# A change to a kernel

A Trainium2 kernel in raw Bass. Each change is traced through the code before it is run; then its result is given, and at the end why.

## The inputs

From the reference program:

~~~python
kernel_name = 'mk_seq_postln_d1_jaxref_r8_e1e9b4'
~~~

The reference program's inputs, by name, type and shape:

~~~text
L0_attn_hidden_states: float32 [4, 1024, 256]
L0_attn_wq: float32 [256, 256]
L0_attn_wk: float32 [256, 64]
L0_attn_wv: float32 [256, 64]
L0_attn_wo: float32 [256, 256]
L0_ffn_gate_w: int32 [1024, 256]
L0_ffn_gate_scale: float32 [1024]
L0_ffn_up_w: int32 [1024, 256]
L0_ffn_up_scale: float32 [1024]
L0_ffn_down_w: int32 [256, 1024]
L0_ffn_down_scale: float32 [256]
~~~

## The kernel

This version passes the check below. Parts that the changes do not touch are left out, as marked.

~~~python
from contextlib import ExitStack
import concourse.bass as bass
from concourse import mybir
B, S, E = 4, 1024, 256
T = B * S
H, HKV, D = 16, 4, 16
G = H // HKV
I = 1024
ZERO_POINT = 128.0
EPS = 1e-5
P = 128
CH = 512
KE = E // P
KI = I // P
HALF = D // 2
PAIRS = B * HKV // 2
UNITS = 2
# ... lines 18 to 20 left out
GROUPS = 2
GROUP = P // GROUPS
ROWS = COMBOS * D
Q_LOADS = 16 * GROUPS * 2
K_LOADS = 16 * GROUPS * COMBOS
# ... lines 26 to 39 left out
BLOCKS = 2 * B
# ... lines 41 to 43 left out
HALVES = UNITS * QH
# ... lines 45 to 49 left out
WEIGHTS_AT = 5
# ... lines 51 to 54 left out
TT = CH // P
# ... lines 56 to 61 left out
def layer(nc, x, xT, wq, wkv, wo, gate_w, gate_scale, up_w, up_scale, down_w, down_scale,
          cos, sin_q, cos_k, sin_k, identity, out):
    ctx = ExitStack()
    with ctx:
        def sb(name, shape, dt=fp32, scope=ctx):
            return scope.enter_context(nc.sbuf_tensor(name, shape, dt))
        def sem(name):
            return ctx.enter_context(nc.semaphore(name))
        q_parts = nc.dram_tensor("q_parts", (B * H, D, 2, S), fp32).ap()
# ... lines 71 to 75 left out
        wo_sb = sb("wo_sb", [P, KE, E])
        wo_h, wo_l = sb("wo_h", [P, KE, E], f32r), sb("wo_l", [P, KE, E], f32r)
# ... lines 78 to 89 left out
        x_in = [attn[:, m, :].rearrange("p (k c) -> p k c", k=KE) for m in range(BLOCKS)]
        wq_sb, wkv_sb = sb("wq_sb", [P, KE, E], fp32, one), sb("wkv_sb", [P, KE, 2 * HKV * D], fp32, one)
# ... lines 92 to 97 left out
        high = [sb(f"high{c}", [P, CH], f32r, one) for c in range(4)]
        low = [sb(f"low{c}", [P, CH], f32r, one) for c in range(4)]
        one.close()
        gate_h, gate_l = sb("gate_h", [P, KE, I], f32r), sb("gate_l", [P, KE, I], f32r)
        up_h, up_l = sb("up_h", [P, KE, I], f32r), sb("up_l", [P, KE, I], f32r)
        down_h, down_l = sb("down_h", [P, KI, E], f32r), sb("down_l", [P, KI, E], f32r)
        sums = sb("sums", [P, PER])
        inv_sums = sb("inv_sums", [P, PER])
        inv_rows = sb("inv_rows", [P, S])
        wait_carrier, table_carrier = sb("wait_carrier", [P, 1]), sb("table_carrier", [P, 1])
        low_max, low_row = sb("low_max", [P, 3]), sb("low_row", [1, 3 * P])
        any_low, no_low = sb("any_low", [1, 1]), sb("no_low", [1, 1], i32)
        pv_sb = [sb(f"pv_sb{c}", [P, CH]) for c in range(QH)]
        stats = sb("stats", [P, TT, 6])
        mean_var = sb("mean_var", [P, TT, 2])
        var_eps = sb("var_eps", [P, TT])
        rstd = sb("rstd", [P, TT])
        minus_mean, offset = sb("minus_mean", [P, TT]), sb("offset", [P, TT])
        attn_l = [sb(f"attn_l{c}", [P, KE, CH], f32r) for c in range(2)]
        two = ExitStack()
        w_raw = sb("w_raw", [P, I], i32, two)
        w_f = sb("w_f", [P, I], fp32, two)
        above = [sb(f"above{c}", [P, CH], fp32, two) for c in range(2)]
        k_max = [sb(f"k_max{s}", [P, S + CH], f32r, two) for s in range(UNITS)]
        q_sb = [sb(f"q_sb{k}", [P, G // GROUPS, CH], f32r, two) for k in range(HALVES)]
        k_sb = [sb(f"k_sb{s}", [P, S], f32r, two) for s in range(UNITS)]
        probs = [sb(f"probs{c}", [P, G, CH], fp32, two) for c in range(2)]
        block_max = [sb(f"block_max{c}", [P, G * QT * SLOTS], fp32, two) for c in range(2)]
        row_max = [sb(f"row_max{c}", [P, G * QT], fp32, two) for c in range(2)]
        shift_rows = [sb(f"shift_rows{c}", [P, SHIFT, G * QT], f32r, two) for c in range(2)]
        shift = [sb(f"shift{c}", [P, SQ], fp32, two) for c in range(2)]
        two.close()
        three = ExitStack()
        attn_h = [sb(f"attn_h{c}", [P, KE, CH], f32r, three) for c in range(2)]
        x_res = [sb(f"x_res{c}", [P, TT, E], fp32, three) for c in range(2)]
        x1T_h, x1T_l = [sb("x1T_h0", [P, KE, CH], f32r, three)], [sb("x1T_l0", [P, KE, CH], f32r, three)]
        x1 = [sb(f"x1_{c}", [P, TT, E], fp32, three) for c in range(2)]
        stats2 = sb("stats2", [P, TT, 6], fp32, three)
        mean_var2 = sb("mean_var2", [P, TT, 2], fp32, three)
        var_eps2 = sb("var_eps2", [P, TT], fp32, three)
        rstd2 = sb("rstd2", [P, TT], fp32, three)
        minus_mean2, offset2 = sb("minus_mean2", [P, TT], fp32, three), sb("offset2", [P, TT], fp32, three)
        x1T_h.append(sb("x1T_h1", [P, KE, CH], f32r, three))
        x1T_l.append(sb("x1T_l1", [P, KE, CH], f32r, three))
        silu = [sb(f"silu{c}", [P, CH], fp32, three) for c in range(2)]
        hid = [sb(f"hid{c}", [P, CH], fp32, three) for c in range(2)]
        hid_h, hid_l = sb("hid_h", [P, KI, CH], f32r, three), sb("hid_l", [P, KI, CH], f32r, three)
        y = [v_all[:, TT * c:TT * (c + 1)].rearrange("p u t d -> p u (t d)") for c in range(2)]
        three.close()
        pair_bank = [ctx.enter_context(nc.psum_tensor(f"pair_bank{c}", [P, 2, CH], fp32)) for c in range(2)]
        ring_bank = [ctx.enter_context(nc.psum_tensor(f"ring_bank{c}", [P, CH], fp32)) for c in range(BANKS)]
        pv_bank = ctx.enter_context(nc.psum_tensor("pv_bank", [P, CH], fp32))
        sum_bank = [pv_bank, ring_bank[2]]
        q_bank = [pair_bank[0][:, 0, :], pair_bank[0][:, 1, :]]
        early_banks = [ring_bank[0][:], ring_bank[1][:], pair_bank[1][:, 1, :], pair_bank[1][:, 0, :]]
        k_bank, v_bank = ring_bank[2], pv_bank
        def q_bank_of(m, j):
            return pv_bank[:] if (m, j) == (BLOCKS - 1, 1) else q_bank[j]
        wq_loaded, wkv_loaded, k_tables_loaded = sem("wq_loaded"), sem("wkv_loaded"), sem("k_tables_loaded")
# ... lines 157 to 162 stand in the diff
        stored = [sem(f"stored{c}") for c in range(4)]
        k_parts_ready, k_rot_ready, k_hi_ready, k_lo_ready = (sem(n) for n in ("k_parts_ready", "k_rot_ready", "k_hi_ready", "k_lo_ready"))
        k_rows_ready, k_cos_ready, k_sin_ready, k_swapped, k_half_loaded = (sem(n) for n in ("k_rows_ready", "k_cos_ready", "k_sin_ready", "k_swapped", "k_half_loaded"))
        k_gap_ready = sem("k_gap_ready")
        k_stored = [sem(f"k_stored{b}") for b in range(B)]
        signs_ready, gap_h_ready, gap_l_ready, gap_stored = (sem(n) for n in ("signs_ready", "gap_h_ready", "gap_l_ready", "gap_stored"))
        memsets, cleared, warm_ready = sem("memsets"), sem("cleared"), sem("warm_ready")
        q_loaded = [sem(f"q_loaded{k}") for k in range(HALVES)]
        kmax_loaded = [sem(f"kmax_loaded{s}") for s in range(UNITS)]
        kv_loaded = [sem(f"kv_loaded{s}") for s in range(UNITS)]
        shift_loaded = [sem(f"shift_loaded{k}") for k in range(HALVES)]
        scores_ready, probs_ready, pv_done = sem("scores_ready"), sem("probs_ready"), sem("pv_done")
        above_ready = sem("above_ready")
        ring_ready, ring_used, row_max_ready = sem("ring_ready"), sem("ring_used"), sem("row_max_ready")
        shift_h_ready, shift_l_ready, shift_ready = sem("shift_h_ready"), sem("shift_l_ready"), sem("shift_ready")
        pv_copied = sem("pv_copied")
        attn_stored = [sem(f"attn_stored{c}") for c in range(QH)]
        sums_loaded, inv_ready, inv_stored, inv_loaded, norm_done = (sem(n) for n in ("sums_loaded", "inv_ready", "inv_stored", "inv_loaded", "norm_done"))
        raw_loaded, w_cast, w_high, w_split = sem("raw_loaded"), sem("w_cast"), sem("w_high"), sem("w_split")
        low_ready, low_loaded, any_low_ready, no_low_ready = sem("low_ready"), sem("low_loaded"), sem("any_low_ready"), sem("no_low_ready")
        wo_h_ready, wo_split, attn_h_ready = sem("wo_h_ready"), sem("wo_split"), sem("attn_h_ready")
        attn_in_ready, res_loaded = sem("attn_in_ready"), [sem(f"res_loaded{c}") for c in range(2)]
        wo_ready, res_added, stats_ready, mv_ready = sem("wo_ready"), sem("res_added"), sem("stats_ready"), sem("mv_ready")
        offset_ready, offset2_ready = sem("offset_ready"), sem("offset2_ready")
        eps_added, rstd_ready, x1_ready = sem("eps_added"), sem("rstd_ready"), sem("x1_ready")
        x1T_ready, x1T_h_ready, x1T_l_ready = sem("x1T_ready"), sem("x1T_h_ready"), sem("x1T_l_ready")
        gu_ready, silu_ready, hid_ready, hid_h_ready, hid_l_ready = sem("gu_ready"), sem("silu_ready"), sem("hid_ready"), sem("hid_h_ready"), sem("hid_l_ready")
        down_ready, scaled, sum_ready = sem("down_ready"), sem("scaled"), sem("sum_ready")
        stats2_ready, mv2_ready, eps2_added, rstd2_ready, y_ready = sem("stats2_ready"), sem("mv2_ready"), sem("eps2_added"), sem("rstd2_ready"), sem("y_ready")
        out_stored = [sem(f"out_stored{c}") for c in range(2)]
        tail_sum, tail_stats, tail_mv, tail_eps = ([sem(f"{n}{h}") for h in range(2)] for n in ("tail_sum", "tail_stats", "tail_mv", "tail_eps"))
        tail_rstd, tail_offset, tail_y = ([sem(f"{n}{h}") for h in range(2)] for n in ("tail_rstd", "tail_offset", "tail_y"))
        tail_last = sem("tail_last")
        last_gu, last_silu, last_hid, last_hid_h, last_hid_l = ([sem(f"{n}{h}") for h in range(2)] for n in ("last_gu", "last_silu", "last_hid", "last_hid_h", "last_hid_l"))
        xT_v = xT.rearrange("(k p) t -> p k t", p=P)
        x_v = x.rearrange("(c t p) e -> c p t e", p=P, t=TT)
        out_v = out.rearrange("(c t p) e -> c p t e", p=P, t=TT)
        def paired(half, t, r):
            return KT * half + t < LEAD or (r == 0 and t in MIXED)
        def divided(half, t, e):
            return KT * half + t >= LEAD and t not in MIXED and e == 1
        def blocks(half, t):
            return [(r, (2 if paired(half, t, r) else 0) if i == 0 else 1) for i in range(2) for r in range(GROUPS)]
        readers, places = [], {}
        def place(key, reader):
            places[key] = len(readers)
            readers.append(reader)
        def step(i):
            half, t = divmod(i // 2, KT)
            return [(half, 4 * t + 2 * (i % 2) + r) for r in range(GROUPS)]
        early = {(n, h): [] for n in range(BLOCKS) for h in range(HOOKS)}
        for b in range(B):
            if b == 0:
                early[2 * b + 2, 0].append(("gap", b))
            early[2 * b + 1, 3].append(("v", b))
        for i in range(2 * LEAD):
            early[divmod(FIRST_STEP + i // 2 * (BLOCKS * HOOKS - FIRST_STEP) // LEAD, HOOKS)].extend(step(i))
        for n in range(BLOCKS):
            for h in range(HOOKS):
                for key in early[n, h]:
                    place(key, key[0] if key[0] in ("v", "gap") else ("above" if blocks(key[0], key[1] // 4)[key[1] % 4][1] == 2 else "max"))
        early_entries = len(readers)
        def maxima_at(g):
            half, t = divmod(g + LEAD, KT)
            return (half, t) if half < HALVES * PAIRS else None
        def shift_at(g):
            n, t = divmod(g, KT)
            return n + 1 if t == HIGH_AT and n + 1 < HALVES * PAIRS else None
        def loop_entries(g):
            if not maxima_at(g):
                return []
            half, t = maxima_at(g)
            if t in MIXED:
                ahead, u = maxima_at(g + 1)
                return [(ahead, 4 * u + 1)] + [(half, 4 * t + e) for e in range(4)]
            return [(half, MAXES + t)] + [(half, 4 * t + e) for e in (0, 3, 2)]
        for g in range(HALVES * PAIRS * KT):
            for key in loop_entries(g):
                half, e = key
                place(key, "above" if e < MAXES and blocks(half, e // 4)[e % 4][1] == 2 else "max")
        ring_taken = {"max": (ring_used, 1), "above": (above_ready, 1), "v": (v_used, 2), "gap": (gap_l_ready, 1)}
        def taken(pos):
            done, each_time = ring_taken[readers[pos]]
            return done, each_time * readers[:pos + 1].count(readers[pos])
        def taken_through(key):
            return ring_used, readers[:places[key] + 1].count("max")
        def bank_index(pos):
            return pos % EARLY_BANKS if pos < early_entries else (0, 1, EARLY_BANKS)[pos % BANKS]
        def bank_of(key):
            return (early_banks + [ring_bank[BANKS - 1][:]])[bank_index(places[key])]
        def last_in(index, pos):
            return max((p for p in range(max(pos - BANKS - EARLY_BANKS, 0), pos) if bank_index(p) == index), default=None)
        last_reader = {}
        for (half, e), pos in places.items():
            if readers[pos] == "above":
                last_reader[taken(pos)[1]] = taken(places[half, e + GROUPS])
        def max_pair(t):
            return t % QT, t // QT
        def each(n, body):
            for i in range(n):
                body(i, i == 0, i == n - 1)
        def load_q(pair, k, queue):
            s, qh = k // QH, k % QH
            for r in range(GROUPS):
                head = (UNITS * pair + s) * G + 2 * r
                src = q_parts[head:head + 2, :, :, qh * CH:(qh + 1) * CH]
                row = r * GROUP
                queue.dma_start(q_sb[k][row:row + 2 * D].bitcast(fp32), src.rearrange("j r c t -> (r c) j t")).then_inc(q_loaded[k], 16)
                queue.dma_start(q_sb[k][row + 2 * D:row + ROWS].bitcast(fp32), src[:, :, 0].rearrange("j r t -> r j t")).then_inc(q_loaded[k], 16)
        def write_shift(k, o, b, queue):
# ... lines 273 to 286 stand in the diff
            def load_kv(pair, s):
                load_k(k_sb, pair, s, kv_loaded, sp)
            def load_x(m):
                sp.dma_start(x_in[m], xT_v[:, :, m * CH:(m + 1) * CH]).then_inc(x_loaded[m], 16)
            def load_q_tables(c):
# ... lines 292 to 299 stand in the diff
            for dst, src in ((cosk_sb, cos_k), (sink_sb, sin_k)):
                sp.dma_start(dst[:], src).then_inc(k_tables_loaded, 16)
            load_q_tables(1)
            sp.dma_start(ident[:], identity).then_inc(ident_loaded, 16)
            for m in range(2, X_AHEAD):
                load_x(m)
            def load_shift(pair, k):
                sp.wait_ge(shift_ready, HALVES * pair + k + 1)
                for o in range(1 if pair or k else SHIFT):
                    for b in range(P // SQ):
                        write_shift(k, o, b, sp)
            def first_queries():
# ... lines 312 to 322 stand in the diff
                cols = slice(c * CH, (c + 1) * CH)
                for part, buf, ready, count in [((0, high, hi_ready, 2 * m + j + 1), (1, low, lo_ready[j], m + 1))[q] for q in parts]:
                    sp.wait_ge(ready, count)
                    dst = q_parts[H * b:H * (b + 1), j * HALF:(j + 1) * HALF, part, cols]
                    sp.dma_start(dst, buf[slot][:].bitcast(fp32)).then_inc(stored[slot], 16)
            def store_k(b):
                for part, buf, ready in ((0, high_k, k_hi_ready), (1, low_k, k_lo_ready)):
                    sp.wait_ge(ready, b + 1)
                    sp.dma_start(k_parts[b, part, 0:QH].rearrange("c r t -> (c r) t"), buf[:].bitcast(fp32)).then_inc(k_stored[b], 16)
            def store_gap(b, parts=(0, 1)):
                for part, buf, ready in [((0, gap_h, gap_h_ready), (1, gap_l, gap_l_ready))[q] for q in parts]:
                    sp.wait_ge(ready, b + 1)
                    sp.dma_start(k_parts[b, part, QH], buf[:].bitcast(fp32)).then_inc(gap_stored, 16)
            def projections(b, first, last):
                for c in range(2):
                    m = 2 * b + c
                    if m == 0:
                        for part in range(2):
                            store_q(m, 0, (part,))
                            store_q(m, 1, (part,))
                    elif m == 1:
                        store_k(0)
                        store_gap(0, (0,))
# ... lines 346 to 353 stand in the diff
                    else:
                        if last and c == 1:
                            load_q(0, HALVES - 1, sp)
                            load_kv(0, 1)
                        store_q(m, 0)
                        store_q(m, 1)
                    if m == 2:
                        load_kv(0, 0)
                    if m == 3:
                        for slot in range(2, 4):
                            sp.wait_ge(stored[slot], 16 * 2)
                        load_q(0, 1, sp)
                    if m == 4:
                        load_k(k_max, 0, 1, kmax_loaded, sp)
                    if m == 5:
                        load_q(0, QH, sp)
                        load_shift(0, 0)
            def swap_strips(b):
                sp.wait_ge(k_sin_ready, b)
                sp.wait_ge(k_rot_ready, b)
                step = HKV * HALF
                for at in range(0, P, 2 * step):
                    for to, src in ((at, at + step), (at + step, at)):
                        sp.dma_start(k_by_sin[to:to + step, :], k_turn[src:src + step, :]).then_inc(k_swapped, 16)
            def bring_half(b):
                sp.wait_ge(k_rot_ready, b + 1)
                sp.dma_start(k_half[:], rotated_k[HKV * D:P, :]).then_inc(k_half_loaded, 16)
            each(B, projections)
            swap_strips(1)
            def load_scales():
                for dst, src in ((wo_sb, wo.rearrange("(k p) n -> p k n", p=P)), (gate_s, gate_scale),
                                 (up_s, up_scale), (down_s, down_scale)):
                    sp.dma_start(dst[:], src).then_inc(weights_loaded, 16)
            def store_pv(pair, k):
                s, qh = k // QH, k % QH
                cols = slice(qh * CH, (qh + 1) * CH)
                sp.wait_ge(pv_copied, HALVES * pair + k + 1)
                for j in range(G):
                    rows = slice(s * 64 + j * D, s * 64 + (j + 1) * D)
                    sp.dma_start(attn[rows, pair, cols], pv_sb[qh][32 * j:32 * j + D, :]).then_inc(attn_stored[qh], 16)
                sp.dma_start(sums_d[s * G:(s + 1) * G, cols], pv_sb[qh][D::2 * D, :]).then_inc(attn_stored[qh], 16)
            def load_sums(pair):
                for c in range(QH):
                    sp.wait_ge(attn_stored[c], 2 * STORES * pair + 2 * STORES)
                sp.dma_start(sums[:], sums_d.rearrange("h (i u) -> (h i) u", u=PER)).then_inc(sums_loaded, 16)
            def spread_inverses(pair):
                sp.wait_ge(inv_ready, pair + 1)
                if not (isinstance(pair, int) and pair == 0):
                    sp.wait_ge(norm_done, pair)
                sp.dma_start(inv_d.rearrange("h (i u) -> (h i) u", u=PER), inv_sums[:]).then_inc(inv_stored, 16)
                sp.wait_ge(inv_stored, 16 * pair + 16)
                for h in range(UNITS * G):
                    sp.dma_start(inv_rows[h * D:(h + 1) * D, :], inv_d[h:h + 1].broadcast_to([D, S])).then_inc(inv_loaded, 16)
            for slot in range(4):
                sp.wait_ge(stored[slot], 16 * 2 * B)
            sp.wait_ge(v_used, 2 * B)
            def attention(p, first, last):
                for k in range(HALVES):
                    n = HALVES * p + k
                    if not (first and k == 0):
# ... lines 414 to 456 left out
                    if k % QH == 0 and not last:
                        sp.wait_ge(*taken_through((n + 1, LAST_MAX)))
                        if k == 0 and p % 2:
                            sp.wait_ge(k_stored[(p + 1) // 2], 16 * 2)
                            sp.wait_ge(gap_stored, 16 * 2 * ((p + 1) // 2 + 1))
                        load_k(k_max, p + 1, k // QH, kmax_loaded, sp)
# ... lines 463 to 487 left out
        def _(pool):
# ... lines 489 to 491 left out
            for s in range(UNITS):
                for r in range(GROUPS):
# ... lines 494 to 530 left out
            def high_of_k(b):
                after_turn(b)
                pool.wait_ge(k_rot_ready, b + 1)
                pool.wait_ge(k_stored[b - 1], 16 * 2)
# ... lines 535 to 538 left out
            def gap_of(b):
                pool.wait_ge(k_half_loaded, 16 * b)
                pool.tensor_tensor(k_half[:], rotated_k[0:HKV * D, :], k_half[:], ALU.subtract).then_inc(k_gap_ready, 1)
                pool.wait_ge(gap_stored, 16 * 2 * b)
# ... lines 543 to 564 left out
            for b in range(B):
                pool.wait_ge(k_stored[b], 16 * 2)
            pool.wait_ge(gap_stored, 16 * 2 * B)
# ... lines 568 to 573 left out
            for n, (w, w_h, w_l) in enumerate(((gate_w, gate_h, gate_l), (up_w, up_h, up_l), (down_w, down_h, down_l))):
                flat_h, flat_l = (t[:].rearrange("p k n -> p (k n)") for t in (w_h, w_l))
                rows = w.shape[0] // 2
                for half in range(2):
# ... lines 578 to 581 left out
                    done, k = divmod(WEIGHTS_AT + i, HALVES)
                    pool.wait_ge(shift_loaded[k], SHIFTS * (done + 1))
# ... lines 584 to 613 left out
            def rsqrt(m, ve, r, mm, off, added, done, used, off_done):
# ... lines 615 to 617 left out
                pool.tensor_tensor(r[:], ve[:], neg_half[:], ALU.pow).then_inc(done, 1)
                pool.wait_ge(done, m + 1)
# ... lines 620 to 624 left out
            for pair in range(1, PAIRS - 1):
                if pair == PAIRS - 2:
                    for c in range(2):
                        after_turn(HALVES * pair + 3 + c)
                        for k in range(KE):
                            bring_attn(c, c, k)
                after_turn(HALVES * (pair + 1) + 2)
                normalize(pair)
            rsqrt1(0)
            def ffn(b, first, last):
                for c in range(2):
                    m = 2 * b + c
                    for it in range(KI):
# ... lines 638 to 647 left out
                        if it < KE and not last:
# ... lines 649 to 670 left out
        def _(dve):
# ... lines 672 to 675 left out
            def rotary_q(m, j):
# ... lines 677 to 684 left out
                for dst, table in products if j == 0 else products[::-1]:
                    dve.tensor_tensor(dst[:], src, table[:, cols], ALU.mult).then_inc(parts_ready, 1)
# ... lines 687 to 710 left out
            def take_max(half, e):
# ... lines 712 to 717 left out
                col = ((GROUPS * r + i) * QT + qt) * SLOTS + (QH if e >= MAXES else kind)
                if paired(half, t, r):
                    sem_above, count = taken(places[half, e - GROUPS])
# ... lines 721 to 804 left out
            def invert(pair, done):
                dve.wait_ge(sums_loaded, 16 * done)
                if not (isinstance(done, int) and done == 1):
                    dve.wait_ge(inv_stored, 16 * (done - 1))
# ... lines 809 to 838 left out
            def split_x1T(m, c):
                for k in range(KE):
# ... lines 841 to 867 left out
            for k in range(KE):
# ... lines 869 to 913 left out
                dve.wait_ge(tail_stats[h], 2)
                dve.memset(wait_carrier[:], 0.0)
                for t in (2 * h, 2 * h + 1):
                    dve.bn_aggr(mean_var2[:, t, :], stats2[:, t, :]).then_inc(tail_mv[h], 1)
                part = slice(2 * h, 2 * h + 2)
                dve.wait_ge(tail_mv[h], 2)
                if h == 0:
                    dve.wait_ge(y_ready, TT * (2 * B - 1))
                dve.tensor_scalar(minus_mean2[:, part], mean_var2[:, part, 0], -1.0, None, ALU.mult).then_inc(tail_eps[h], 1)
                dve.tensor_scalar(var_eps2[:, part], mean_var2[:, part, 1], EPS, None, ALU.add).then_inc(tail_eps[h], 1)
            dve.wait_ge(scaled, TT * 2 * B)
            dve.tensor_tensor(y[1][:, 0:2, :], y[1][:, 0:2, :], x1[1][:, 0:2, :], ALU.add).then_inc(tail_sum[0], 1)
            tail_moments(0)
            tail_moments(1)
            dve.wait_ge(tail_offset[1], 1)
            dve.tensor_scalar(y[1][:, TT - 1, :], y[1][:, TT - 1, :], rstd2[:, TT - 1:TT], offset2[:, TT - 1:TT], ALU.mult, ALU.add).then_inc(tail_last, 1)
        @block.scalar
        def _(act):
            def high_part(m, j):
                b, c = divmod(m, 2)
                slot = 2 * c + j
                act.wait_ge(rot_ready, 2 * m + j + 1)
                if b:
                    act.wait_ge(stored[slot], 16 * 2 * b)
                act.activation(high[slot][:], rotated[j][:], ACT.Copy).then_inc(hi_ready, 1)
            def high_of_k():
                act.wait_ge(k_rot_ready, 1)
                act.activation(high_k[:], rotated_k[:], ACT.Copy).then_inc(k_hi_ready, 1)
            def copy_k_rows(b):
                act.wait_ge(proj_ready, 3 * (2 * b + 1) + 1)
                act.activation(k_rows[b - 1][:], k_bank[:], ACT.Copy).then_inc(k_rows_ready, 1)
            def copy_v_rows(b):
                act.wait_ge(proj_ready, 3 * (2 * b + 1) + 1)
                if b > 1:
                    act.wait_ge(ring_ready, places["v", b - 2] + 1)
                act.activation(v_rows[b % 2][:], v_bank[:], ACT.Copy).then_inc(v_rows_ready, 1)
            def take_v(b):
                act.wait_ge(memsets, 1)
                act.wait_ge(ring_ready, places["v", b] + 1)
                rows = bank_of(("v", b)).rearrange("p (t c h d) -> p t c h d", t=TT, c=2, h=HKV)
                for c in range(2):
                    dst = v_all[:, HKV * b:HKV * (b + 1), c * TT:(c + 1) * TT, 0:D].rearrange("p h t d -> p t h d")
                    act.activation(dst, rows[:, :, 1 - c], ACT.Copy).then_inc(v_used, 1)
            def gap_high():
                act.wait_ge(ring_ready, places["gap", 0] + 1)
                act.activation(gap_h[:], bank_of(("gap", 0))[0:HKV * D, :], ACT.Copy).then_inc(gap_h_ready, 1)
            def difference(half, t, entries=(0, 1)):
                for e in entries:
                    r, kind = blocks(half, t)[e]
                    if kind == 2:
                        key = (half, 4 * t + e)
                        act.wait_ge(ring_ready, places[key] + 1)
                        count = taken(places[key])[1]
                        if count > 2:
                            act.wait_ge(*last_reader[count - 2])
                        act.activation(above[(count - 1) % 2][:], bank_of(key), ACT.Relu).then_inc(above_ready, 1)
            def early_takes(n, h):
                for key in early[n, h]:
                    if key[0] == "v":
# ... lines 973 to 978 stand in the diff
                    high_of_k()
                early_takes(m, 0)
                if m == 2:
                    gap_high()
                if m:
                    high_part(m - 1, 0)
                early_takes(m, 1)
                if c:
                    if b:
                        copy_k_rows(b)
                    copy_v_rows(b)
# ... lines 990 to 995 stand in the diff
                for k in range(KE):
                    act.wait_ge(x1T_ready, 2 * m + k + 1)
                    act.activation(x1T_h[c][:, k, :], ring_bank[k][:], ACT.Copy).then_inc(x1T_h_ready, 1)
            def copy_pv(n, k, guard):
                act.wait_ge(pv_done, 8 * n + 8)
                if guard is not None:
                    act.wait_ge(*guard)
                act.activation(pv_sb[k % QH][:], pv_bank[:], ACT.Copy).then_inc(pv_copied, 1)
            def attention(p, first, last):
                for k in range(HALVES):
                    n = HALVES * p + k
                    for t in range(KT):
                        g = KT * n + t
                        if maxima_at(g) and g:
                            difference(*maxima_at(g))
                        for pr in range(2):
                            act.wait_ge(scores_ready, 2 * g + pr + 1)
                            if pr == 0 and not (first and k == 0 and t < 2):
                                act.wait_ge(pv_done, g - 1)
                            act.activation(probs[t % 2][:, 2 * pr:2 * pr + 2, :], pair_bank[pr][:], ACT.Exp, scale=D ** -0.5).then_inc(probs_ready, 1)
                            if (g, pr) == (0, 0):
                                difference(*maxima_at(g))
                            if (g, pr) == (2, 1):
                                high_part(BLOCKS - 1, 0)
                            if (g, pr) == (3, 1):
                                high_part(BLOCKS - 1, 1)
                            if n + 1 < HALVES * PAIRS:
                                if (t, pr) == (LOW_AT, 1):
                                    act.wait_ge(shift_ready, n + 2)
                                    write_shift((n + 1) % HALVES, 1, 0, act)
                                if (t, pr) == (LOW_AT + 1, 0):
                                    write_shift((n + 1) % HALVES, 1, 1, act)
                                if (t, pr) == (LOW_AT + 1, 1):
                                    write_shift((n + 1) % HALVES, 1, 2, act)
                                    write_shift((n + 1) % HALVES, 1, 3, act)
                        if t == 0 and not (first and k == 0):
                            prev = (k - 1) % HALVES
                            guard = None if first and k < 3 else (attn_stored[prev % QH], 2 * STORES * p + (STORES * ((k - 1) // QH) if k else -STORES))
                            copy_pv(n - 1, prev, guard)
            def apply_norm(m, src, dst, r, off, ready, done):
                act.wait_ge(ready, m + 1)
                for t in range(TT):
                    act.activation(dst[:, t, :], src[:, t, :], ACT.Identity, bias=off[:, t:t + 1], scale=r[:, t:t + 1]).then_inc(done, 1)
            def norm1_apply(m, c):
                if m > 1:
                    act.wait_ge(sum_ready, m - 1)
                apply_norm(m, x_res[c], x1[c], rstd, offset, offset_ready, x1_ready)
            def norm2_apply(m, c):
                apply_norm(m, y[c], y[c], rstd2, offset2, offset2_ready, y_ready)
            each(PAIRS, attention)
            act.wait_ge(weights_loaded, 16 * 4)
            act.activation(table_carrier[:], neg_half[:, 0:1], ACT.Silu)
            copy_pv(HALVES * PAIRS - 1, HALVES - 1, (attn_stored[(HALVES - 1) % QH], 2 * STORES * PAIRS - STORES))
            def hid_high(n, it):
                act.wait_ge(hid_ready, n + 1)
                act.activation(hid_h[:, it, :], hid[it % 2][:], ACT.Copy).then_inc(hid_h_ready, 1)
            def ffn(b, first, last):
                for c in range(2):
                    m = 2 * b + c
# ... lines 1055 to 1085 left out
        def _(pe):
# ... lines 1087 to 1097 left out
            def max_block(half, e):
# ... lines 1099 to 1101 left out
                qt, i = max_pair(t)
                r, kind = blocks(half, t)[which]
                rows = slice(r * GROUP, r * GROUP + ROWS)
                first, last = (WIDE, CH) if e >= MAXES else (0, WIDE if divided(half, t, which) else CH)
                pe.matmul(bank[:, 0:last - first], q_sb[k][rows, i, qt * P:(qt + 1) * P], k_max[k // QH][rows, kind * CH + first:kind * CH + last],
                          start=True, stop=True).then_inc(ring_ready, 1)
            def max_loaded(half):
                k = half % HALVES
                pe.wait_ge(q_loaded[k], Q_LOADS * (half // HALVES + 1))
                if k % QH == 0:
                    pe.wait_ge(kmax_loaded[k // QH], K_LOADS * (half // HALVES + 1))
            def transpose_v(b):
                pe.wait_ge(v_rows_ready, b + 1)
                bank = free_bank(("v", b))
                for t in range(TT):
                    ins = pe.transpose(bank[:, t * P:(t + 1) * P], v_rows[b % 2][:, t * P:(t + 1) * P], ident[:])
                ins.then_inc(ring_ready, 1)
            def early_work(n, h):
                for key in early[n, h]:
                    if key[0] == "v":
                        pe.wait_ge(ident_loaded, 16)
                        transpose_v(key[1])
                    elif key[0] == "gap":
                        make_gap()
                    else:
                        if key[1] == 0:
                            max_loaded(key[0])
                        max_block(*key)
            def project_q(m, j, k):
                i = 2 * m + j
                if k == 0 and i == 0:
                    pe.wait_ge(wq_loaded, 16)
                if k == 0 and (m, j) == (BLOCKS - 1, 1):
                    pe.wait_ge(v_rows_ready, B)
                elif k == 0 and i >= 2:
                    before, which = divmod(i - 2, 2)
                    pe.wait_ge(parts_ready, Q_PARTS * before + 2 + 2 * which)
                ins = pe.matmul(q_bank_of(m, j), wq_sb[:, k, j * P:(j + 1) * P], x_in[m][:, k, :], start=(k == 0), stop=(k == KE - 1))
                if k == KE - 1:
                    ins.then_inc(proj_ready, 1)
            def project_kv(m, k):
                b, c = divmod(m, 2)
                if k == 0 and m == 0:
                    pe.wait_ge(wkv_loaded, 16)
                if k == 0 and c == 0 and b:
                    if b == 1:
                        pe.wait_ge(k_parts_ready, K_PARTS)
                    else:
                        pe.wait_ge(k_rows_ready, b - 1)
                    pe.wait_ge(v_rows_ready, b)
                for side in range(2):
                    values = side != c
                    rows, cols = (slice(HKV * D * i, HKV * D * (i + 1)) for i in (side, int(values)))
                    ins = pe.matmul((v_bank if values else k_bank)[rows, :], wkv_sb[:, k, cols], x_in[m][:, k, :], start=(k == 0), stop=(k == KE - 1))
                if k == KE - 1:
                    ins.then_inc(proj_ready, 1)
            def make_gap():
                pe.wait_ge(signs_ready, 1)
                pe.wait_ge(k_rot_ready, 1)
# ... lines 1161 to 1169 stand in the diff
                        project_q(m, j - 1, k)
                    if m or h:
                        early_work(*divmod(HOOKS * m + h - 1, HOOKS))
            early_work(BLOCKS - 1, HOOKS - 1)
            pe.wait_ge(parts_ready, Q_PARTS * (BLOCKS - 1) + 2)
            pe.wait_ge(memsets, 6)
            def pv(g, n, k, t, first_use):
                head = 2 * (n // HALVES) + k // QH
                if g == 0:
                    pe.wait_ge(parts_ready, Q_PARTS * BLOCKS)
                if t == 0 and not first_use:
                    pe.wait_ge(pv_copied, n)
                for j in range(G):
                    ins = pe.matmul(pv_bank[32 * j:32 * j + D + 1, :], v_all[:, head, t, 0:D + 1], probs[t % 2][:, 2 * (j % 2) + j // 2, :],
                                    start=(t == 0), stop=(t == KT - 1))
                ins.then_inc(pv_done, 1)
            def project_part(m, c, h, first, count):
                terms = [(t, v, w, k) for t in (0, 1) for v, w in ((attn_h, wo_h), (attn_l, wo_h), (attn_h, wo_l)) for k in range(KE)]
                for q in range(first, first + count):
                    t, v, w, k = terms[q]
                    ins = pe.matmul(ring_bank[h][:, t * E:(t + 1) * E], v[c][:, k, (2 * h + t) * P:(2 * h + t + 1) * P], w[:, k, :],
                                    start=(q % 6 == 0), stop=(q % 6 == 5))
                if first + count == len(terms):
                    ins.then_inc(wo_ready, 1)
            def project_out(m, c):
                pe.wait_ge(attn_in_ready, 2 * m + 2)
                for h in range(2):
                    pe.wait_ge(x1T_l_ready, 2 * m - 1 + h)
                    project_part(m, c, h, 0, 12)
            def transpose_x1(m, c):
                pe.wait_ge(x1_ready, TT * m + TT)
                for k in range(KE):
                    for t in range(TT):
                        ins = pe.transpose(ring_bank[k][:, t * P:(t + 1) * P], x1[c][:, t, k * P:(k + 1) * P], ident[:])
                    ins.then_inc(x1T_ready, 1)
            def transpose_first(k):
                pe.wait_ge(x1_ready, TT)
                if k:
                    pe.wait_ge(x1T_l_ready, k)
                for t in range(TT):
                    ins = pe.transpose(ring_bank[2][:, t * P:(t + 1) * P], x1[0][:, t, k * P:(k + 1) * P], ident[:])
                ins.then_inc(x1T_ready, 1)
            def attention(p, first, last):
                for k in range(HALVES):
                    n = HALVES * p + k
                    s = k // QH
                    for t in range(KT):
                        g = KT * n + t
                        later = maxima_at(g)
                        if later and later[1] == 0:
                            max_loaded(later[0])
                        def scores(pr):
                            if first and k == 0 and t == 0:
                                if pr:
                                    for index in range(2, EARLY_BANKS):
                                        pe.wait_ge(*taken(last_in(index, early_entries)))
                            else:
                                pe.wait_ge(probs_ready, 2 * g + pr - 1)
                            if t == 0 and pr == 0:
# ... lines 1229 to 1231 left out
                            for r in range(GROUPS):
# ... lines 1233 to 1273 left out
                        if last and k >= QH:
# ... lines 1275 to 1282 left out
                            if k == HALVES - 1 and t >= KT - KE:
                                transpose_first(t - (KT - KE))
# ... lines 1285 to 1287 left out
            def feed_forward(low_weights):
                def gate_up(m, c, it, fresh):
                    if not fresh:
                        pe.wait_ge(hid_ready, KI * m + it - 1)
                    for u, (w_h, w_l) in enumerate(((gate_h, gate_l), (up_h, up_l))):
                        terms = [(w_h, x1T_h), (w_h, x1T_l)] + ([(w_l, x1T_h)] if low_weights else [])
                        terms = [(w, v, k) for w, v in terms for k in range(KE)]
# ... lines 1295 to 1297 left out
                def gate_up_last(m, c):
                    it = KI - 1
                    for h in range(2):
                        pe.wait_ge(hid_ready, KI * m + it - 1 + h)
                        cols = slice(h * (CH // 2), (h + 1) * (CH // 2))
                        for u, (w_h, w_l) in enumerate(((gate_h, gate_l), (up_h, up_l))):
                            terms = [(w_h, x1T_h), (w_h, x1T_l)] + ([(w_l, x1T_h)] if low_weights else [])
                            terms = [(w, v, k) for w, v in terms for k in range(KE)]
# ... lines 1306 to 1361 left out
def kernel(**inputs):
# ... lines 1363 to 1371 left out
    arrays = {
# ... lines 1373 to 1375 left out
        "wkv": np.concatenate([wk, a["L0_attn_wv"]], axis=1),
# ... lines 1377 to 1396 left out
~~~

## The check

Each version is built for the chip and then run in the instruction-level simulator with its race detector on. The run must end, and the outputs must be finite and agree with the reference within bounds. A version can fail by a data race, a semaphore race, a deadlock, NaN or inf, wrong values, a read of memory that it has not written, or a refusal by the build. The simulator fills memory that was never written with NaN and refuses most reads of bytes that still belong to an earlier tile.

## Change 1, to the kernel above

~~~diff
--- before.py
+++ after.py
@@ -157,6 +157,7 @@
         q_tables_loaded = [sem(f"q_tables_loaded{c}") for c in range(2)]
         weights_loaded, ident_loaded = sem("weights_loaded"), sem("ident_loaded")
         x_loaded = [sem(f"x_loaded{m}") for m in range(BLOCKS)]
+        x_parts_loaded = [sem(f"x_parts_loaded{k}") for k in range(KE)]
         proj_ready, v_used, v_rows_ready = sem("proj_ready"), sem("v_used"), sem("v_rows_ready")
         parts_ready, rot_ready, hi_ready = sem("parts_ready"), sem("rot_ready"), sem("hi_ready")
         lo_ready = [sem(f"lo_ready{j}") for j in range(2)]
@@ -273,14 +274,19 @@
             dst = q_sb[k][ROWS + o::GROUP].rearrange("r j (q b p) -> r (j q) b p", q=QT, p=SQ)[:, :, b, :]
             src = shift[k % 2][b * SQ + o * G * QT:b * SQ + (o + 1) * G * QT]
             queue.dma_start(dst.bitcast(fp32), src).then_inc(shift_loaded[k], 16)
-        def load_k(dst, pair, s, done, queue):
+        def load_k(dst, pair, s, done, queue, groups=range(GROUPS)):
             parts = QH + 1 if dst is k_max else QH
             head = UNITS * pair + s
-            for r in range(GROUPS):
+            for r in groups:
                 for combo, part in enumerate((0, 0, 1)):
                     src = k_parts[head // HKV, part, 0:parts].rearrange("c (d h) t -> d h c t", h=HKV)[:, head % HKV]
                     row = r * GROUP + (combo if combo < 2 else 2 * D)
                     queue.dma_start(dst[s][row:row + D * (2 if combo < 2 else 1):2 if combo < 2 else 1].bitcast(fp32).rearrange("d (c t) -> d c t", c=parts), src).then_inc(done[s], 16)
+        def first_keys(r, queue):
+            queue.wait_ge(k_stored[0], 16 * 2)
+            queue.wait_ge(gap_stored, 16 * 2)
+            queue.wait_ge(memsets, 6)
+            load_k(k_max, 0, 0, kmax_loaded, queue, (r,))
         block = ctx.enter_context(nc.Block())
         @block.sync
         def _(sp):
@@ -292,8 +298,8 @@
                 cols = slice(c * CH, (c + 1) * CH)
                 for dst, src in ((cos_sb, cos), (sinq_sb, sin_q)):
                     sp.dma_start(dst[:, cols], src[:, cols]).then_inc(q_tables_loaded[c], 16)
-            sp.dma_start(wkv_sb[:], wkv.rearrange("(k p) n -> p k n", p=P)).then_inc(wkv_loaded, 16)
-            load_x(0)
+            for k in range(KE):
+                sp.dma_start(x_in[0][:, k, :], xT_v[:, k, 0:CH]).then_inc(x_parts_loaded[k], 16)
             sp.dma_start(wq_sb[:], wq.rearrange("(k p) n -> p k n", p=P)).then_inc(wq_loaded, 16)
             load_q_tables(0)
             load_x(1)
@@ -312,11 +318,6 @@
                 for slot in range(2):
                     sp.wait_ge(stored[slot], 16 * 2)
                 load_q(0, 0, sp)
-            def first_keys():
-                sp.wait_ge(k_stored[0], 16 * 2)
-                sp.wait_ge(gap_stored, 16 * 2)
-                sp.wait_ge(memsets, 6)
-                load_k(k_max, 0, 0, kmax_loaded, sp)
             def store_q(m, j, parts=(0, 1)):
                 b, c = divmod(m, 2)
                 slot = 2 * c + j
@@ -346,8 +347,8 @@
                         store_q(m, 0, (0,))
                         store_gap(0, (1,))
                         first_queries()
+                        first_keys(0, sp)
                         store_q(m, 0, (1,))
-                        first_keys()
                         store_q(m, 1)
                         for later in range(X_AHEAD, BLOCKS):
                             load_x(later)
@@ -973,6 +974,7 @@
                         take_v(key[1])
                     elif key[0] != "gap" and key[1] % 4 < 2:
                         difference(key[0], key[1] // 4, (key[1] % 4,))
+            act.dma_start(wkv_sb[:], wkv.rearrange("(k p) n -> p k n", p=P)).then_inc(wkv_loaded, 16)
             for m in range(BLOCKS):
                 b, c = divmod(m, 2)
                 if m == 2:
@@ -990,6 +992,8 @@
                 early_takes(m, 2)
                 if m:
                     high_part(m - 1, 1)
+                if m == 2:
+                    first_keys(1, act)
                 for h in range(3, HOOKS):
                     early_takes(m, h)
             def split_x1T(m, c):
@@ -1161,9 +1165,12 @@
                 bank = free_bank(("gap", 0))
                 pe.matmul(bank[0:HKV * D, :], key_signs[:], rotated_k[:], start=True, stop=True).then_inc(ring_ready, 1)
             for m in range(BLOCKS):
-                pe.wait_ge(x_loaded[m], 16)
+                if m:
+                    pe.wait_ge(x_loaded[m], 16)
                 for h in range(HOOKS):
                     j, k = divmod(h, KE)
+                    if m == 0 and j == 0:
+                        pe.wait_ge(x_parts_loaded[k], 16)
                     if j == 0:
                         project_kv(m, k)
                     else:
~~~

### Trace

1. The hunks, in order.
- Semaphores: `x_parts_loaded`, one per k (KE = 256/128 = 2).
- `load_k`: a new argument `groups=range(GROUPS)`; a new helper `first_keys(r, queue)` with three waits and one group of `k_max[0]`, counted on `kmax_loaded[0]`.
- sync start: the `wkv_sb` load and `load_x(0)` go; two loads of `x_in[0][:, k, :]` come in.
- sync: the old `first_keys()` goes.
- sync, m == 1: `first_keys(0, sp)` now stands before `store_q(m, 0, (1,))`.
- scalar start: the `wkv_sb` load, on `wkv_loaded`.
- scalar, m == 2: `first_keys(1, act)` after `high_part(1, 1)`.
- tensor: `x_loaded[0]` is no longer waited on; `x_parts_loaded[k]` is waited on at m = 0, j = 0.

2. Do the split x loads cover the same bytes? `x_in[0]` views `attn[:, 0, :]` as `p (k c)`, k = 2. Slice k is [128, 512]; `xT_v[:, k, 0:CH]` is also [128, 512] fp32. The old load wrote [128, 2, 512] from the same columns. The two slices together are exactly that. Each k has its own semaphore, so a partial count of one DMA cannot stand in for the other, which is the hazard that the Trainium skill describes in DMA: Bandwidth & Descriptors.

3. Does the tensor engine wait before every read of `x_in[0]`? `j, k = divmod(h, KE)`: h = 0 gives (0, 0) and waits `x_parts_loaded[0]` at 16; h = 1 gives (0, 1) and waits `x_parts_loaded[1]` at 16. `project_kv(0, k)` follows each wait. h = 2 gives (1, 0) and `project_q(0, 0, 0)` reads slice 0; h = 3 reads slice 1. Both waits precede these in the same instruction stream. For m = 1 up to the last block, `if m:` keeps `pe.wait_ge(x_loaded[m], 16)`, and `load_x(1)` and the loads from `range(2, X_AHEAD)` and `range(X_AHEAD, BLOCKS)` remain. The printed lines contain no other wait on `x_loaded[0]`, so its missing increment starves nobody there.

4. `wkv_sb` from the scalar queue. `project_kv` has `if k == 0 and m == 0: pe.wait_ge(wkv_loaded, 16)`. There is one increment of 16, as before. The load is the first item after the helper definitions on that engine and waits on nothing. Source and destination are both fp32, so there is no cast; a plain copy from ACT is HWDGE, which the same page of the Trainium skill allows. `wkv_sb` belongs to `one`, whose space is reused later, but the later writers stand behind `k_stored` and `gap_stored`, which follow from projections that passed `wkv_loaded`. The order of the load against reuse is therefore kept.

5. Counts on `kmax_loaded[0]`. A group issues three DMAs, one per combo: 48. Group 0 from sync plus group 1 from scalar make 96. `K_LOADS = 16 * GROUPS * COMBOS`, and the combos are `(0, 0, 1)`, so 16 * 2 * 3 = 96. `max_loaded(0)` waits for 96. Can other increments fill that total? `load_k(k_max, 0, 1, ...)` counts on `kmax_loaded[1]`. The load for pair 1 stands behind `sp.wait_ge(*taken_through((n + 1, LAST_MAX)))`, which needs maxima of matmuls that already passed 96. The wait is met only by all six DMAs, whichever queue finishes first. Later calls keep the default `groups` and add 96 per pair, on which `K_LOADS * (half // HALVES + 1)` counts.

6. Are the rows of the two groups disjoint, and do the loads stand behind the memsets? `row = r * GROUP + ...` with GROUP = 64: group 0 covers rows 0 to 47, group 1 rows 64 to 111. Both queues wait `memsets` at 6, the count the tensor engine also uses, before writing. Both wait `k_stored[0]` at 32 and `gap_stored` at 32, so the DRAM reads of `k_parts[0]` follow completed stores. Each queue makes its own waits, so nothing rests on one queue knowing about the other.

7. Can `gap_stored` reach 32 by a store of batch 1? The gap store of batch 1 needs the rotated keys of batch 1, hence `copy_k_rows(1)` at m = 3 on scalar, after the new wait. Sync also still waits for 32 itself before going on. The first 32 come from batch 0.

8. Can scalar block for ever at m = 2? Its wait needs sync to pass `store_k(0)`, `store_gap(0, (0,))`, `store_q(1, 0, (0,))` and `store_gap(0, (1,))`. These need `k_hi_ready` 1, `gap_h_ready` 1 and `hi_ready` 3. `high_of_k()`, `gap_high()` and `high_part(1, 0)` all come earlier in scalar's m = 2 pass. The m = 0 stores need `hi_ready` 1 and 2, given by `high_part(0, 0)` and `high_part(0, 1)` at m = 1. `first_queries` is issued by sync after the second gap store, so it does not gate scalar's wait. The low halves and `gap_l_ready` come from lines that are left out.

9. The reverse cycle: does scalar need a first maximum before it issues group 1? `early_takes(2, 0)` holds `("gap", 0)`, which is skipped there. A step (0, 0) at hook (2, 1) or (2, 2) would make `difference` wait for a matmul that waits for 96, while group 1 stands behind it: a deadlock. The place is `divmod(FIRST_STEP, HOOKS)`, and the values of `FIRST_STEP` and `HOOKS` are left out. The gap bank is filled only at (2, 0), and it must be copied, stored to DRAM and loaded back before that step can run, so a step two hooks later would stall the tensor engine; but this is not proof. The question stays open, with no printed line giving the cycle.

10. Sync's new order. `first_keys(0, sp)` no longer follows `store_q(1, 0, (1,))`. Its waits are the gap, keys and memsets, none of which that store produces. The store itself raises `stored[2]`, which `high_part(3, 0)` needs at scalar's m = 4, later than m = 2. Scalar at m = 3 runs `high_part(2, 0)` and waits `stored[0]` at 32, issued at m = 0. The move closes no cycle.

11. Operands on the new queue. `load_k` bitcasts the f32r destination to fp32, and the source is fp32, so there is no cast. The access patterns are those that sync issued; scalar already issues `write_shift` DMAs. The semaphores grow by two, to roughly 146 named ones against the 256 on the core that the Trainium skill's architecture page gives, of which some are reserved.

12. Weighing. The riskiest new access is scalar's write of rows 64 to 111 of `k_max[0]`; its three waits order it after the memsets and the stores, and `pe.wait_ge(kmax_loaded[k // QH], K_LOADS * ...)` at 96 orders it before the reads. The remaining risk is a deadlock through the position of the first early step or a vector-engine order that is not printed. The printed lines support a run to the end with unchanged values, so the forecast is a pass.

Verdict before the run: it passes the check (chance of passing: 83 in 100).

### Result

The version passed the check.

## Why change 1 passed

A near version failed with a semaphore race:

~~~text
SemaphoreRace: PE (I-7388) waits for semaphore $107 x_loaded0 >= 16, which can be met by SP (I-52) (incremented it to 16) and also by SP (I-53) (incremented it to 32): on hardware the wait may pass after either.
~~~

From that version to this one:

~~~diff
--- before.py
+++ after.py
@@ -158,4 +158,5 @@
         weights_loaded, ident_loaded = sem("weights_loaded"), sem("ident_loaded")
         x_loaded = [sem(f"x_loaded{m}") for m in range(BLOCKS)]
+        x_parts_loaded = [sem(f"x_parts_loaded{k}") for k in range(KE)]
         proj_ready, v_used, v_rows_ready = sem("proj_ready"), sem("v_used"), sem("v_rows_ready")
         parts_ready, rot_ready, hi_ready = sem("parts_ready"), sem("rot_ready"), sem("hi_ready")
@@ -299,5 +300,5 @@
                     sp.dma_start(dst[:, cols], src[:, cols]).then_inc(q_tables_loaded[c], 16)
             for k in range(KE):
-                sp.dma_start(x_in[0][:, k, :], xT_v[:, k, 0:CH]).then_inc(x_loaded[0], 16)
+                sp.dma_start(x_in[0][:, k, :], xT_v[:, k, 0:CH]).then_inc(x_parts_loaded[k], 16)
             sp.dma_start(wq_sb[:], wq.rearrange("(k p) n -> p k n", p=P)).then_inc(wq_loaded, 16)
             load_q_tables(0)
@@ -1170,5 +1171,5 @@
                     j, k = divmod(h, KE)
                     if m == 0 and j == 0:
-                        pe.wait_ge(x_loaded[0], 16 * (KE if k else 1))
+                        pe.wait_ge(x_parts_loaded[k], 16)
                     if j == 0:
                         project_kv(m, k)
~~~

The easiest place to break was the load of `x_in[0]`, now split into two DMAs that the tensor engine consumes one at a time. The line that keeps it right is `sp.dma_start(x_in[0][:, k, :], xT_v[:, k, 0:CH]).then_inc(x_parts_loaded[k], 16)`, paired with `pe.wait_ge(x_parts_loaded[k], 16)`. Each semaphore has one DMA adding 16, so only that DMA can meet its wait.

The near version put both DMAs on `x_loaded[0]` and waited for `16 * (KE if k else 1)`, that is 16 and then 32. Its message says the wait for `x_loaded0 >= 16` can be met by I-52 or by I-53. Both are issued from SP and their engines finish independently, so increments of slice 1 could fill part of the 16 while slice 0, which `project_kv(0, 0)` reads, has not fully landed. The message states the rule. The Trainium skill's page on DMA bandwidth and descriptors supports it: with two DMAs in flight on one semaphore, the engines' separate increments can fill the count early. The wait for 32 was sound.

The split of `first_keys` over two queues may share `kmax_loaded[0]`, because the tensor engine waits only for the full total: 2 groups, 3 DMAs each, 16 apiece, 96.

On a chip. No chip run of this version is shown, and a pass in the simulator leaves that open.

The trace in hindsight. The forecast was right. Steps 2 and 3 decided it: one semaphore per slice, each waited on before its first read. Step 5 closed the other shared count at 96. Step 7 holds on both of its grounds: the scalar engine runs `first_keys(1, act)` before `copy_k_rows(1)`, and `store_gap` issues on sync, which waits for 32 itself in `first_keys(0, sp)` before any later gap store; the lines that store the gap of batch 1 are left out. Step 9 left open a deadlock through `FIRST_STEP` and `HOOKS`, whose values are left out; the result settles it for this build. Step 8's reliance on left-out low halves and `gap_l_ready` is settled likewise. Step 11's "roughly 146" rests partly on left-out sizes.

To carry over. When one load is split into several DMAs that are consumed one by one, check that each wait for less than the full total has its own semaphore, or that every increment it does not count is ordered after the wait or after the increments that it counts; a shared one is sound only in that case or where the wait is for the sum of all increments issued.
